# A change to a kernel

A Trainium2 kernel in raw Bass. Each change is traced through the code before it is run; then its result is given, and at the end why.

## The inputs

From the reference program:

~~~python
kernel_name = 'mk_seq_preln_d1_jaxref_r4_e9ffb5'
~~~

The reference program's inputs, by name, type and shape:

~~~text
L0_attn_x: float32 [2, 2048, 256]
L0_attn_Wq: float32 [256, 256]
L0_attn_bq: float32 [256]
L0_attn_Wk: float32 [256, 256]
L0_attn_bk: float32 [256]
L0_attn_Wv: float32 [256, 256]
L0_attn_bv: float32 [256]
L0_attn_Wo: float32 [256, 256]
L0_attn_bo: float32 [256]
L0_attn_decay_params: float32 [16, 2]
L0_attn_mix_weights: float32 [16, 2]
L0_ffn_W1: float32 [1024, 256]
L0_ffn_b1: float32 [1024]
L0_ffn_W2: float32 [256, 1024]
L0_ffn_b2: float32 [256]
~~~

## The kernel

This version passes the check below. Parts that the changes do not touch are left out, as marked.

~~~python
from contextlib import ExitStack
import concourse.bass as bass
from concourse import mybir
F32 = mybir.dt.float32
F16 = mybir.dt.float16
ALU = mybir.AluOpType
ACT = mybir.ActivationFunctionType
AX = mybir.AxisListType
P = 128
BATCH, SEQ, EMBED = 2, 2048, 256
HEADS, HEAD_DIM, DECAYS = 16, 16, 2
FF = 4 * EMBED
EC = EMBED // P
FC = FF // P
BLOCKS = SEQ // P
PAIRS = HEADS // 2
STEPS = BATCH * PAIRS
GROUP = 512
TILES = GROUP // P
GROUPS = BATCH * SEQ // GROUP
HALF = SEQ // 2
LEVELS = (1024, 512, 256, 128)
RAW = len(LEVELS)
ROWS = DECAYS * HEAD_DIM
STACK = 3 * ROWS
MAXROWS = 2
SCALE = 32.0
W_SCALE = 64.0
MAXUNIT = 1024.0
LN_EPS = 1e-5
Q_EPS = 1e-5
QUADS = 16
def lead(ap, n):
    p, x = ap.shape
    return ap.unsqueeze(1).broadcast_to([p, n, x])
# ... lines 36 to 58 left out
class PairBuilder:
    CHUNKS = 2 * (RAW + 1)
# ... lines 61 to 67 left out
        self.qk_in = sem("qk_in")
        self.decayed_ready, self.hi_ready, self.lo_ready = sem("decayed_ready"), sem("hi_ready"), sem("lo_ready")
    LOADS = 6
    def load(self, sp, pair):
        half = P // 2
        q_rows = self.scr["q"].rearrange("n b m (h r) t -> (b m h) r n t", r=ROWS)[pair]
        sp.dma_start(self.qk[0:half], q_rows).then_inc(self.qk_in, QUADS)
        k_rows = self.scr["k"].rearrange("b m (h r) t -> (b m h) r t", r=ROWS)[pair]
        sp.dma_start(self.qk[half:P], k_rows.unsqueeze(1).broadcast_to([ROWS, DECAYS, SEQ])
                     ).then_inc(self.qk_in, QUADS)
        factors = self.scr["table"].rearrange("(h s) n x -> h s n x", s=2)[pair % PAIRS]
        for k in range(2):
            for s in range(2):
                first = k * half + s * ROWS
                sp.dma_start(self.table[first:first + ROWS],
                             factors[s].unsqueeze(0).broadcast_to([HEAD_DIM, DECAYS, 2 * HALF])
                             ).then_inc(self.qk_in, QUADS)
    def loaded(self, builds):
        return self.LOADS * QUADS * (builds + 1)
    def at(self, c):
        return (RAW if c < 2 else (c - 2) // 2), c % 2
# ... lines 89 to 93 left out
    def factors(self, level, side):
        hs = LEVELS[level]
        part = self.table[:, 2 * HALF - hs:2 * HALF] if side == 0 else self.table[:, 0:hs]
        return lead(part, HALF // hs)
# ... lines 98 to 102 left out
    def multiply(self, c):
        level, side = self.at(c)
        self.nc.gpsimd.tensor_tensor(self.source(c), self.half_view(self.qk[:], level, side),
                                     self.factors(level, side), ALU.mult).then_inc(self.decayed_ready, 1)
    def cast(self, act, c, builds):
        level, side = self.at(c)
        if level < RAW:
            act.wait_ge(self.decayed_ready, (self.CHUNKS - 2) * builds + c - 1)
        self.nc.scalar.copy(self.half_view(self.hi[:, level], level, side), self.source(c)).then_inc(self.hi_ready, 1)
    def rest(self, eng, ops, c, builds):
        level, side = self.at(c)
        eng.wait_ge(self.hi_ready, self.CHUNKS * builds + c + 1)
        ops.tensor_tensor(self.half_view(self.lo[:, level], level, side), self.source(c),
                                     self.half_view(self.hi[:, level], level, side), ALU.subtract).then_inc(self.lo_ready, 1)
def token_block(nc, a, keep, builder, scr):
    ident, wot = keep["ident"], keep["wot"]
    with ExitStack() as ctx:
        def sb(name, shape, dt=F32):
            return ctx.enter_context(nc.sbuf_tensor(name, shape, dt))
        def sem(name):
            return ctx.enter_context(nc.semaphore(name))
# ... lines 124 to 157 left out
        turn = ctx.enter_context(nc.psum_tensor("turn", [P, EC, GROUP], F32))
        v_bank = ctx.enter_context(nc.psum_tensor("v_bank", [P, 2, 512], F32))
        qk_bank = ctx.enter_context(nc.psum_tensor("qk_bank", [P, 4, GROUP], F32))
# ... lines 161 to 176 left out
        DVE_STEPS = 3
        STORES = 1 + 2 + 2 * DECAYS
        HALF_GROUPS = GROUPS // BATCH
# ... lines 180 to 182 left out
        def _(sp):
            def load_x(g, u):
                sp.dma_start(x[:, u], x_groups[g]).then_inc(x_loaded[u], QUADS)
            def store(b, at, kb, g, u, x_after=True, first_pair=False):
                sp.wait_ge(v_taken, 2 * g + 4)
                sp.dma_start(scr["v"][b].rearrange("h p k c -> p h k c")[:, :, bass.ds(kb, TILES)],
                             v_out[:, u]).then_inc(stored[u], QUADS)
                if x_after:
                    sp.wait_ge(turned, g + 3)
                    load_x(g + 3, 1 - u)
                if first_pair:
                    builder.load(sp, 0)
                sp.wait_ge(q_taken, 2 * g + 4)
                sp.wait_ge(k_taken, 2 * g + 4)
                for m in range(2):
                    sp.dma_start(scr["k"][b, m, :, bass.ds(at, GROUP)], k_out[:, u, m, :]).then_inc(stored[u], QUADS)
                for m in range(2):
                    for n in range(DECAYS):
                        sp.dma_start(scr["q"][n, b, m, :, bass.ds(at, GROUP)],
                                     q_out[:, u, m, n, :]).then_inc(stored[u], QUADS)
            load_x(0, 0)
            for m, (name, chunks) in enumerate((("W1", FC), ("W2", EC))):
                sp.dma_start(w_rows[:, m].rearrange("p (c e) -> p c e", c=chunks),
                             a[name].rearrange("(c p) e -> p c e", p=P)).then_inc(ffn_w_in, QUADS)
            for m, name in ((2, "Wv"), (1, "Wk"), (0, "Wq"), (3, "Wo")):
                sp.dma_start(wn[:, m], a[name].rearrange("(c p) e -> p c e", p=P)).then_inc(w_in, QUADS)
            load_x(1, 1)
            for u in range(2):
                sp.sem_inc(stored[u], STORES * QUADS)
            sp.wait_ge(turned, 2)
            load_x(2, 0)
            with sp.Fori(0, HALF_GROUPS // 2) as i:
                for u in range(2):
                    g = 2 * i + u
                    store(0, i * (2 * GROUP) + u * GROUP, i * (2 * TILES) + u * TILES, g, u)
            sp.wait_ge(tables_out, 2 * QUADS)
            for u in range(2):
                sp.wait_ge(stored[u], (HALF_GROUPS // 2 + 1) * STORES * QUADS)
            for g in range(HALF_GROUPS, GROUPS):
                u = g % 2
                at = (g - HALF_GROUPS) * GROUP
                store(1, at, at // P, g, u, x_after=g + 3 < GROUPS, first_pair=g == HALF_GROUPS)
            for u in range(2):
                sp.wait_ge(stored[u], (GROUPS // 2 + 1) * STORES * QUADS)
# ... lines 227 to 229 left out
            def then(ins):
                steps[0] += 1
                ins.then_inc(pool_step, 1)
                pool.wait_ge(pool_step, steps[0])
# ... lines 234 to 303 left out
                def step(ins):
                    taken[0] += 1
                    ins.then_inc(dve_step, 1)
                    dve.wait_ge(dve_step, DVE_STEPS * g + taken[0])
# ... lines 308 to 380 left out
        def _(act):
# ... lines 382 to 392 left out
            act.dma_start(keep["b1_col"][:], a["b1"].rearrange("(c p) -> p c", p=P),
                          allow_slow_non_contiguous=True).then_inc(later_in, QUADS)
            def root(g):
                act.wait_ge(sqrt_in, g + 1)
                nc.scalar.activation(rstd[:], rstd[:], ACT.Sqrt).then_inc(sqrt_out, 1)
# ... lines 398 to 415 left out
            root(1)
            def body(g, u, more, casts=()):
                if more >= 1:
                    x_t_of(g + 1, 1 - u)
                if more >= 2:
                    root(g + 2)
                for c in casts:
                    if c == 0:
                        act.wait_ge(builder.qk_in, builder.loaded(0))
                    builder.cast(act, c, 0)
                act.wait_ge(stored[u], STORES * QUADS * (g // 2 + 1))
# ... lines 427 to 443 left out
        def _(pe):
            def turn_x(g, u):
                pe.wait_ge(hat_done, g + 1)
                pe.wait_ge(xt_dve, g + 1)
                pe.wait_ge(xt_act, g + 1)
                for c in range(EC):
                    for t in range(TILES):
                        last = nc.tensor.transpose(turn[:, c, t * P:(t + 1) * P], x[:, u, t, c * P:(c + 1) * P], ident[:])
                last.then_inc(turned, 1)
            def turn_w(m):
                for ec in range(EC):
                    for fc in range(EC):
                        last = nc.tensor.transpose(qk_bank[:, m, (ec * EC + fc) * P:(ec * EC + fc + 1) * P],
                                                   wn[:, m, fc, ec * P:(ec + 1) * P], ident[:])
                last.then_inc(w_turned, 1)
            pe.sem_inc(turned, 1)
            pe.sem_inc(qk_done, 8)
            pe.wait_ge(ident_done, 1)
            turn_x(0, 0)
            pe.wait_ge(w_in, 4 * QUADS)
            for m in (2, 1, 0, 3):
                turn_w(m)
            pe.wait_ge(sums_ready, 2)
            nc.tensor.matmul(v_bank[:, 0, 0:2], ones[:], abs_sum[:], start=True, stop=True).then_inc(total_ready, 1)
            pe.wait_ge(w_taken, 4)
            pe.wait_ge(w_lo_ready, 3)
            pe.wait_ge(cuts_ready, 1)
            def body(g, u, more):
                pe.wait_ge(xt_dve, g + 2)
                pe.wait_ge(xt_act, g + 2)
                pe.wait_ge(v_taken, 2 * g + 2)
                parts = [(c, x_part, w_part) for c in range(EC)
                         for x_part, w_part in ((xt_hi, w_hi), (xt_lo, w_hi), (xt_hi, w_lo))]
                for t in range(TILES):
                    for j, (c, x_part, w_part) in enumerate(parts):
                        last = nc.tensor.matmul(v_bank[:, t // 2, (t % 2) * EMBED:(t % 2 + 1) * EMBED],
                                                x_part[:, u, c, t * P:(t + 1) * P], w_part[:, 2, c],
                                                start=(j == 0), stop=(j == len(parts) - 1), skip_group_check=True)
                    if t % 2:
                        last.then_inc(v_done, 1)
                if more >= 1:
                    turn_x(g + 1, 1 - u)
                for k, (w, m) in enumerate(((1, 0), (1, 1), (0, 0), (0, 1))):
                    if k == 0:
                        pe.wait_ge(k_taken, 2 * g + 2)
                    if k == 2:
                        pe.wait_ge(q_taken, 2 * g + 2)
                    for j, (c, x_part, w_part) in enumerate(parts):
                        last = nc.tensor.matmul(qk_bank[:, k], w_part[:, w, c, m * P:(m + 1) * P], x_part[:, u, c],
                                                start=(j == 0), stop=(j == len(parts) - 1))
                    last.then_inc(qk_done, 1)
            for_groups(pe, body)
SLOTS = BLOCKS * 2
UNIT_SLOTS = BLOCKS // 2
UNITS = 4
LEAD = UNIT_SLOTS + 4
RING = 3
ITEMS = 4
RED_SLOT, TURN_SLOT = 4, 5
RING_STEP = ITEMS * SLOTS + UNITS
AHEAD_ITEMS = ITEMS * LEAD + 1
EXPS = 2 * SLOTS
def ring_item(slot, k):
    turns = sum(1 for s in range(min(slot, 0), max(slot, 0)) if s % UNIT_SLOTS == TURN_SLOT and s >= 1 - UNIT_SLOTS)
    return ITEMS * slot + k + (turns if slot > 0 else -turns)
def score_parts(block, side):
    at = block * P
    parts = []
    for level, hs in enumerate(LEVELS):
        mate = (at // hs) ^ 1
        for col in range(mate * hs, (mate + 1) * hs, min(hs, 512)):
            parts.append((level, col, min(hs, 512)))
    parts.append((RAW, at, P))
    return [p for p in parts if side is None or p[1] // HALF == side]
def attention_block(nc, keep, builder, scr):
    ident = keep["ident"]
    with ExitStack() as ctx:
        def sb(name, shape, dt=F32):
            return ctx.enter_context(nc.sbuf_tensor(name, shape, dt))
        def sem(name):
            return ctx.enter_context(nc.semaphore(name))
# ... lines 525 to 530 left out
        part_max = sb("part_max", [P, 2, UNIT_SLOTS, 5])
# ... lines 532 to 538 left out
        tile = [ctx.enter_context(nc.psum_tensor(f"tile{t}", [P, 2, 512], F32)) for t in range(2)]
        ring = ctx.enter_context(nc.psum_tensor("ring", [P, RING, 512], F32))
        acc = ctx.enter_context(nc.psum_tensor("acc", [P, 512], F32))
# ... lines 542 to 545 left out
        ring_free = sem("ring_free")
        acc_full, acc_free = sem("acc_full"), sem("acc_free")
        out_stored = [sem(f"out_stored{h}") for h in range(2)]
        blocks_seen = sem("blocks_seen")
        max_ready, max_seen = sem("max_ready"), sem("max_seen")
        repeated_ready = sem("repeated_ready")
        rows_ready, rows_in = sem("rows_ready"), sem("rows_in")
        diag_ready = sem("diag_ready")
        stack_free = [sem(f"stack_free{h}") for h in range(2)]
        raw_in = [sem(f"raw_in{h}") for h in range(2)]
        k_in = [[sem(f"k_in{h}_{x}") for x in range(2)] for h in range(2)]
        q_in = [[sem(f"q_in{h}_{x}") for x in range(2)] for h in range(2)]
        mask_in = [sem(f"mask_in{h}") for h in range(2)]
        v_in = [sem(f"v_in{h}") for h in range(2)]
        qk_in, lo_ready = builder.qk_in, builder.lo_ready
        unit_ready, const_ready = sem("unit_ready"), sem("const_ready")
        LO_ROWS = RAW * UNIT_SLOTS
        CHUNKS = builder.CHUNKS
        PART_DMAS = 3
# ... lines 565 to 571 left out
        hi_slot = (0, 1, 4, 5, 7, 8, 10, 12, 14, 15)
        @block.sync
        def _(sp):
            def load_part(h, k, done, level, count, first, columns):
                row = (2 * k + h) * ROWS
                hi, lo = builder.hi, builder.lo
                for j, part in enumerate((hi, lo, hi) if k else (hi, hi, lo)):
# ... lines 579 to 583 left out
                    else:
                        dst = q_stack[h][j * ROWS:(j + 1) * ROWS, :, level]
                    sp.dma_start(dst, src).then_inc(done, QUADS)
            def load_raw(h, builds):
                sp.wait_ge(lo_ready, CHUNKS * (builds - 1) + 2)
                for k in range(2):
                    load_part(h, k, raw_in[h], RAW, 1, 0, SEQ)
            def load_q(h, half):
                load_part(h, 0, q_in[h][half], 0, RAW, half * HALF, HALF)
            def load_k(h, levels=(0, 1)):
                for x in levels:
                    load_part(h, 1, k_in[h][x], 2 * x, 2, 0, SEQ)
            def load_v(h, pair):
                sp.dma_start(v_ones[h][:], scr["v"].rearrange("b (h s) p k c -> (b h) s p k c", s=2)[pair, h]
                             ).then_inc(v_in[h], QUADS)
            def load_mask(h, pair):
                sp.dma_start(mask[h][:], masks[pair % PAIRS, h]
                             ).then_inc(mask_in[h], QUADS)
            def store_max_rows(h, half, count):
                sp.wait_ge(rows_ready, count)
                sp.dma_start(q_stack[h][STACK:STACK + MAXROWS, half, 0:RAW],
                             max_rows[:]).then_inc(rows_in, QUADS)
            def store_out(i, u):
                sp.wait_ge(acc_free, UNITS * i + u + 2)
                h, half = u // 2, u % 2
                row = (i // PAIRS) * HEADS + i * 2 + (half * HEADS + h)
                sp.dma_start(scr["out"].rearrange("b f h r t -> (b f h) r t")[row], heads_out[:, u % 2]
                             ).then_inc(out_stored[u % 2], QUADS)
# ... lines 612 to 616 left out
            load_q(0, 1)
            load_v(0, 0)
            load_raw(1, 1)
            load_q(1, 0)
            builder.load(sp, 1)
            store_max_rows(0, 0, 1)
            with sp.Fori(0, STEPS) as i:
                sp.wait_ge(stack_free[1], i + 1)
                load_k(1)
                load_q(1, 1)
                sp.wait_ge(acc_free, UNITS * i + 1)
                load_v(1, i)
                store_max_rows(0, 1, UNITS * i + 2)
                sp.wait_ge(blocks_seen, SLOTS * i + BLOCKS + 1)
                load_mask(0, (i + 1) % STEPS)
                load_raw(0, i + 2)
                store_out(i, 0)
                store_max_rows(1, 0, UNITS * i + 3)
                sp.wait_ge(lo_ready, CHUNKS * (i + 1) + 6)
                sp.wait_ge(stack_free[0], i + 1)
                load_k(0, levels=(0,))
                sp.wait_ge(lo_ready, CHUNKS * (i + 2))
                load_q(0, 0)
                load_k(0, levels=(1,))
                load_q(0, 1)
                store_out(i, 1)
                load_v(0, (i + 1) % STEPS)
                store_max_rows(1, 1, UNITS * i + 4)
                builder.load(sp, (i + 2) % STEPS)
                sp.wait_ge(blocks_seen, SLOTS * i + 2 * BLOCKS + 1)
                load_mask(1, (i + 1) % STEPS)
                load_raw(1, i + 2)
                store_out(i, 2)
                load_q(1, 0)
                store_max_rows(0, 0, UNITS * i + 5)
                store_out(i, 3)
            for h in range(2):
                sp.wait_ge(out_stored[h], (2 * STEPS + 1) * QUADS)
                sp.wait_ge(mask_in[h], QUADS * (STEPS + 1))
                sp.wait_ge(raw_in[h], 2 * PART_DMAS * QUADS * (STEPS + 1))
                sp.wait_ge(q_in[h][0], PART_DMAS * QUADS * (STEPS + 1))
                for done in (q_in[h][1], k_in[h][0], k_in[h][1]):
                    sp.wait_ge(done, PART_DMAS * QUADS * (STEPS + 1 - h))
            sp.wait_ge(v_in[0], QUADS * (STEPS + 1))
            sp.wait_ge(v_in[1], QUADS * STEPS)
            sp.wait_ge(qk_in, builder.loaded(STEPS + 1))
            sp.wait_ge(rows_in, QUADS * (UNITS * STEPS + 1))
        @block.gpsimd
        def _(pool):
            def level_free(level, builds):
                for h in range(2):
                    for done in (q_in[h][0], q_in[h][1], k_in[h][level // 2]):
                        pool.wait_ge(done, PART_DMAS * QUADS * builds)
            def free(c, builds):
                level, side = builder.at(c)
                if side == 0 and level != 3:
                    level_free(level, builds)
                if c == 2:
                    pool.wait_ge(qk_in, builder.loaded(builds))
                pool.wait_ge(lo_ready, CHUNKS * builds + max(c - 1, 2))
            def diag_minus_max(h, half, count):
                pool.wait_ge(max_ready, count)
                part = diag[h][:, half * UNIT_SLOTS:(half + 1) * UNIT_SLOTS]
                nc.gpsimd.tensor_tensor(part, part, row_max[:, half].unsqueeze(2).broadcast_to([P, UNIT_SLOTS, P]),
                                        ALU.subtract).then_inc(diag_ready, 1)
            pool.sem_inc(diag_ready, 1)
            diag_minus_max(0, 0, 1)
            with pool.Fori(0, STEPS) as i:
                for u in range(1, UNITS + 1):
                    for step, c in pool_steps[u - 1]:
                        if step == "product":
                            free(c, i + 1)
                            builder.multiply(c)
                        else:
                            builder.rest(pool, nc.gpsimd, c, i + 1)
                    diag_minus_max((u // 2) % 2, u % 2, UNITS * i + u + 1)
        @block.scalar
        def _(act):
            def cast(c, builds):
                if c == 0:
                    act.wait_ge(qk_in, builder.loaded(builds))
                    for h in range(2):
                        act.wait_ge(raw_in[h], 2 * PART_DMAS * QUADS * builds)
                builder.cast(act, c, builds)
            act.sem_inc(acc_free, 1)
            for h in range(2):
                act.sem_inc(out_stored[h], QUADS)
            act.wait_ge(unit_ready, 1)
            for h in range(2):
                rows = k_stack[h][STACK:STACK + MAXROWS, 0:RAW].rearrange("p l x -> p (l x)")
                nc.scalar.copy(rows, unit[STACK:STACK + MAXROWS].broadcast_to([MAXROWS, RAW * SEQ])
                               ).then_inc(const_ready, 1)
            def repeat_max(par, count):
                act.wait_ge(max_ready, count)
                nc.scalar.copy(max_repeated[:], row_max[:, par].unsqueeze(1).broadcast_to([P, MAXROWS * RAW, UNIT_SLOTS])
                               ).then_inc(repeated_ready, 1)
            nc.scalar.activation(warm[:], ident[:, 0:1], ACT.Exp)
            repeat_max(0, 1)
            act.sem_inc(exp_done, 2)
            with act.Fori(0, STEPS) as i:
                def take_unit(u):
                    act.wait_ge(acc_full, UNITS * i + u + 1)
                    act.wait_ge(out_stored[u % 2], QUADS * (2 * i + u // 2 + 1))
                    nc.scalar.copy(heads_out[:, u % 2], acc[:]).then_inc(acc_free, 1)
                for s in range(SLOTS):
                    act.wait_ge(probs_used, s + 1)
                    for t in (2 * s, 2 * s + 1):
                        if s % UNIT_SLOTS == TURN_SLOT and t % 2:
                            u = s // UNIT_SLOTS + 1
                            repeat_max(u % 2, UNITS * i + u + 1)
                        act.wait_ge(tile_full, t + 1)
                        nc.scalar.activation(probs[:, t % 4], tile[t % 2][:].rearrange("p a b -> p (a b)"), ACT.Exp,
                                             scale=1.0 / (SCALE * SCALE * HEAD_DIM ** 0.5)).then_inc(exp_done, 1)
                    if s % UNIT_SLOTS == 0 and s > 0:
                        take_unit(s // UNIT_SLOTS - 1)
                    for c in range(CHUNKS):
                        if hi_slot[c] == s:
                            cast(c, i + 1)
                take_unit(UNITS - 1)
                act.drain()
                act.sem_inc(probs_used, -SLOTS)
                act.sem_inc(tile_full, -EXPS)
        @block.vector
        def _(dve):
            def ring_bank(n):
                return ring[:, n % RING]
            def max_block(slot, b, i):
                h, q = b // BLOCKS % 2, b % BLOCKS
                out = part_max[:, b // UNIT_SLOTS % 2, b % UNIT_SLOTS]
                for k in range(ITEMS):
                    n = ring_item(slot, k)
                    if q == 0 and k == ITEMS - 1:
                        dve.wait_ge(mask_in[h], QUADS * (i + 1 + b // SLOTS))
                    dve.wait_ge(ring_full, n + AHEAD_ITEMS + 1)
                    if k < ITEMS - 1:
                        nc.vector.tensor_reduce(out[:, k:k + 1], ring_bank(n), AX.X, ALU.max).then_inc(ring_free, 1)
                        continue
                    nc.vector.tensor_reduce(out[:, 3:4], ring_bank(n)[:, 0:3 * P], AX.X,
                                            ALU.max).then_inc(blocks_seen, 1)
                    nc.vector.tensor_tensor_reduce(out=diag[h][:, q], in0=ring_bank(n)[:, 3 * P:4 * P], in1=mask[h][:],
                                                   scale=1.0, scalar=-3.0e38, op0=ALU.mult, op1=ALU.max,
                                                   accum_out=out[:, 4:5]).then_inc(ring_free, 1)
            def finish_max(par, seen, count):
                dve.wait_ge(blocks_seen, seen)
                if count is not None:
                    dve.wait_ge(diag_ready, count)
                nc.vector.tensor_reduce(row_max[:, par], part_max[:, par], AX.X, ALU.max).then_inc(max_ready, 1)
            def split_max(slot, unit_count):
                n = ring_item(slot, ITEMS)
                dve.wait_ge(ring_full, n + AHEAD_ITEMS + 1)
                if unit_count is not None:
                    dve.wait_ge(rows_in, QUADS * unit_count)
                src = ring_bank(n)[0:MAXROWS * LO_ROWS, 0:P]
                nc.vector.tensor_scalar(max_rows[:], src, -1.0 / MAXUNIT, None, ALU.mult).then_inc(max_seen, 1)
                dve.wait_ge(max_seen, (unit_count if unit_count is not None else 0) + 1)
                nc.vector.scalar_tensor_tensor(out=max_rows[LO_ROWS:], in0=src[LO_ROWS:], scalar=-1.0 / MAXUNIT,
                                               in1=max_rows[LO_ROWS:], op0=ALU.mult,
                                               op1=ALU.subtract).then_inc(rows_ready, 1)
                nc.vector.tensor_copy(scrap[:], src[0:UNIT_SLOTS, 0:1]).then_inc(ring_free, 1)
            nc.vector.memset(unit[:], MAXUNIT).then_inc(unit_ready, 1)
            for s in range(-LEAD, 0):
                max_block(s, s + LEAD, 0)
                if s % UNIT_SLOTS == RED_SLOT and s + LEAD >= UNIT_SLOTS:
                    finish_max(0, s + LEAD + 1, None)
                if s % UNIT_SLOTS == TURN_SLOT and s + LEAD >= UNIT_SLOTS:
                    split_max(s, None)
            with dve.Fori(0, STEPS) as i:
                for s in range(SLOTS):
                    max_block(s, s + LEAD, i)
                    u = s // UNIT_SLOTS + 1
                    if s % UNIT_SLOTS == RED_SLOT:
                        finish_max(u % 2, SLOTS * i + s + LEAD + 1, UNITS * i + u)
                    if s % UNIT_SLOTS == TURN_SLOT:
                        split_max(s, UNITS * i + u)
                dve.drain()
                dve.sem_inc(ring_full, -RING_STEP)
        @block.tensor
        def _(pe):
            def max_scores(slot, b, ks, i):
                h, q = b // BLOCKS % 2, b % BLOCKS
                q0 = q * P % HALF
                parts = score_parts(q, None)
                banks = [[parts[0]], [parts[1]], [parts[2]], parts[3:]]
                for k in ks:
                    n = ring_item(slot, k)
                    if n + AHEAD_ITEMS - RING + 1 > 0:
                        pe.wait_ge(ring_free, n + AHEAD_ITEMS - RING + 1)
                    need = {(0, 0): (k_in[h][0], q_in[h][0]), (0, 3): (k_in[h][1],),
                            (UNIT_SLOTS, 0): (q_in[h][1],)}.get((q, k), ())
                    for done in need:
                        pe.wait_ge(done, PART_DMAS * QUADS * (i + 1 + b // SLOTS))
                    if (q, k) == (0, 3):
                        pe.wait_ge(raw_in[h], 2 * PART_DMAS * QUADS * (i + 1 + b // SLOTS))
                    col = 0
                    for j, (level, first, width) in enumerate(banks[k]):
                        last = nc.tensor.matmul(ring[:, n % RING, col:col + width],
                                                q_stack[h][0:STACK, q // UNIT_SLOTS, level, q0:q0 + P],
                                                k_stack[h][0:STACK, level, first:first + width],
                                                start=(j == 0), stop=True, skip_group_check=True)
                        col += width
                    last.then_inc(ring_full, 1)
            def turn_max(slot, count):
                n = ring_item(slot, ITEMS)
                pe.wait_ge(ring_free, n + AHEAD_ITEMS - RING + 1)
                pe.wait_ge(repeated_ready, count)
                nc.tensor.transpose(ring[0:MAXROWS * LO_ROWS, n % RING, 0:P],
                                    max_repeated[:].rearrange("p r b -> p (r b)"), ident[:]).then_inc(ring_full, 1)
            def scores(t):
                u, kb = t // BLOCKS, t % BLOCKS
                h, half = u // 2, u % 2
                pe.wait_ge(exp_done, t + 1)
                started = set()
                for level, first, width in score_parts(kb, half):
                    col = first - half * HALF
                    bank, at = col // 512, col % 512
                    out = tile[t % 2][:, bank, at:at + width]
                    if level == RAW:
                        last = nc.tensor.matmul(out, diag[h][:, kb], ident[:], is_transpose=True,
                                                start=bank not in started, stop=True, skip_group_check=True)
                    else:
                        last = nc.tensor.matmul(out, k_stack[h][:, level, kb * P:(kb + 1) * P],
                                                q_stack[h][:, half, level, col:col + width],
                                                start=bank not in started, stop=True, skip_group_check=True)
                    started.add(bank)
                last.then_inc(tile_full, 1)
            def products(j):
                u = j // UNIT_SLOTS
                h = u // 2
                for par in range(2):
                    t = 2 * j + par
                    pe.wait_ge(exp_done, t + 3)
                    for qt in range(2):
                        row = (2 * par + qt) * ROWS
                        last = nc.tensor.matmul(acc[row:row + ROWS], v_ones[h][:, t % BLOCKS],
                                                probs[:, t % 4, qt * 512:(qt + 1) * 512],
                                                start=(j % UNIT_SLOTS == 0), stop=(j % UNIT_SLOTS == UNIT_SLOTS - 1),
                                                skip_group_check=True)
                        if j % (2 * UNIT_SLOTS) == 2 * UNIT_SLOTS - 1 and (par, qt) == (0, 0):
                            last.then_inc(stack_free[h], 1)
                        if j % UNIT_SLOTS == UNIT_SLOTS - 1 and (par, qt) == (0, 1):
                            last.then_inc(probs_used, 1)
                last.then_inc(acc_full if j % UNIT_SLOTS == UNIT_SLOTS - 1 else probs_used, 1)
            pe.sem_inc(probs_used, 2)
            pe.sem_inc(stack_free[1], 1)
            for s in range(-LEAD, 0):
                max_scores(s, s + LEAD, range(ITEMS), 0)
                if s % UNIT_SLOTS == TURN_SLOT and s + LEAD >= UNIT_SLOTS:
                    turn_max(s, 1)
            pe.wait_ge(const_ready, 2)
            with pe.Fori(0, STEPS) as i:
                for s in range(SLOTS):
                    if s % UNIT_SLOTS == 0:
                        u = s // UNIT_SLOTS
                        pe.wait_ge(rows_in, QUADS * (UNITS * i + u + 1))
                        pe.wait_ge(diag_ready, UNITS * i + u + 2)
                    scores(2 * s)
                    max_scores(s, s + LEAD, (0, 1), i)
                    scores(2 * s + 1)
                    if s == SLOTS - 1:
                        products(s - 1)
                    max_scores(s, s + LEAD, (2, 3), i)
                    j = s if s == SLOTS - 1 else s - 1
                    if j >= 0:
                        if j % UNIT_SLOTS == 0:
                            pe.wait_ge(acc_free, UNITS * i + j // UNIT_SLOTS + 1)
                        if j % (2 * UNIT_SLOTS) == 0:
                            pe.wait_ge(v_in[j // (2 * UNIT_SLOTS)], QUADS * (i + 1))
                        products(j)
                    if s % UNIT_SLOTS == TURN_SLOT:
                        turn_max(s, UNITS * i + s // UNIT_SLOTS + 2)
                pe.drain()
                pe.sem_inc(exp_done, -EXPS)
                pe.sem_inc(ring_free, -RING_STEP)
def ffn_block(nc, a, keep, scr, out):
    ident, wot, ternary = keep["ident"], keep["wot"], keep["ternary"]
    PART = HEADS * GROUP // P
    with ExitStack() as ctx:
        def sb(name, shape, dt=F32):
            return ctx.enter_context(nc.sbuf_tensor(name, shape, dt))
        def sem(name):
            return ctx.enter_context(nc.semaphore(name))
# ... lines 898 to 921 left out
        up = ctx.enter_context(nc.psum_tensor("up", [P, 2, GROUP], F32))
        attn = ctx.enter_context(nc.psum_tensor("attn", [P, TILES, EMBED], F32))
        turn = ctx.enter_context(nc.psum_tensor("turn2", [P, EC, GROUP], F32))
        down = ctx.enter_context(nc.psum_tensor("down", [P, TILES, EMBED], F32))
        loaded = [sem(f"loaded{u}") for u in range(2)]
# ... lines 927 to 937 left out
        W_BANKS = 4
        LOADS = 2 * EC + 1
        TURN_AT = 6
        DVE_STEPS = 4
        LOOPED = GROUPS - 2
# ... lines 943 to 947 left out
        def w_bank(q):
            q = q % W_BANKS
            return up[:, q] if q < 2 else down[:, 2 * (q - 2):2 * (q - 1)].rearrange("p t e -> p (t e)")
        @block.sync
        def _(sp):
            def load_p_sums(pair, u):
                for r in range(2):
                    sp.dma_start(p_sums_in[:, u, r], p_scr[pair, u, r].rearrange("h (j x) -> h j x", x=PART)
                                 ).then_inc(p_sums_loaded[u], QUADS)
            def load(pair, u):
                for c in range(EC):
                    for r in range(2):
                        sp.dma_start(sums_in[:, u, c, r], out_scr[pair, u, c, r]).then_inc(loaded[u], QUADS)
                sp.dma_start(x_in[:, u], x_groups[pair * 2 + u]).then_inc(loaded[u], QUADS)
            def store_inverse(g):
                sp.wait_ge(inv_ready, g + 1)
                sp.dma_start(scr["inv"][g], inv[:]).then_inc(inv_stored, QUADS)
            def spread_inverse(g, u):
                sp.wait_ge(inv_stored, (g + 1) * QUADS)
                rows = scr["inv"][g].rearrange("(c h j) x -> c h (j x)", c=EC, h=HEADS // EC)
                for c in range(EC):
                    sp.dma_start(inv_all[:, u, c], rows[c].unsqueeze(1).broadcast_to([HEADS // EC, HEAD_DIM, GROUP])
                                 ).then_inc(inv_in[u], QUADS)
            def body(pair, u, load_next=True):
                g = pair * 2 + u
                if load_next:
                    sp.wait_ge(heads_ready, g + 1)
                    sp.wait_ge(x_bias_ready, g + 1)
                    load_p_sums(pair + 1, u)
                    load(pair + 1, u)
                    store_inverse(g + 2)
                    spread_inverse(g + 2, u)
                sp.wait_ge(result_ready, g + 2)
                sp.dma_start(out_groups[g], result[:, u]).then_inc(stored[u], QUADS)
            for u in range(2):
                sp.sem_inc(stored[u], QUADS)
            for u in range(2):
                load_p_sums(0, u)
            store_inverse(0)
            load(0, 0)
            spread_inverse(0, 0)
            store_inverse(1)
            load(0, 1)
            spread_inverse(1, 1)
            with sp.Fori(0, LOOPED // 2) as i:
                for u in range(2):
                    body(i, u)
            for u in range(2):
                body(LOOPED // 2, u, load_next=False)
            for u in range(2):
                sp.wait_ge(stored[u], (GROUPS // 2 + 1) * QUADS)
        @block.gpsimd
        def _(pool):
            def add_out_bias(g, u):
                pool.wait_ge(loaded[u], LOADS * QUADS * (g // 2 + 1))
                nc.gpsimd.tensor_tensor(x_bias[:], x_in[:, u], lead(keep["bo_all"][:], TILES), ALU.add
                                        ).then_inc(x_bias_ready, 1)
            def add_ffn_bias(g, u, seen):
                pool.wait_ge(y_ready, g + 1)
                pool.wait_ge(result_ready, seen)
                nc.gpsimd.tensor_tensor(y_bias[:, u], y[:], lead(keep["b2_all"][:], TILES), ALU.add
                                        ).then_inc(y_bias_ready, 1)
            def body(g, u, more):
                if more:
                    add_out_bias(g + 1, 1 - u)
                for f in range(FC):
                    pool.wait_ge(h_hi_ready, FC * g + f + 1)
                    nc.gpsimd.tensor_tensor(h_lo[:, f], hidden[:, f], h_hi[:, f], ALU.subtract).then_inc(h_lo_ready, 1)
                if more:
                    add_ffn_bias(g + 1, 1 - u, g + 1)
            add_out_bias(0, 0)
            add_ffn_bias(0, 0, 1)
            for_groups(pool, body)
        @block.scalar
        def _(act):
            def root(g):
                act.wait_ge(sqrt_in, g + 1)
                nc.scalar.activation(rstd[:], rstd[:], ACT.Sqrt).then_inc(sqrt_out, 1)
            def split_z(g):
                act.wait_ge(turned, g + 1)
                nc.scalar.copy(z_hi[:], turn[:]).then_inc(z_hi_ready, 1)
            def body(g, u, more):
                for f in range(FC):
                    act.wait_ge(up_done, FC * g + f + 1)
                    nc.scalar.activation(hidden[:, f], up[:, f % 2], ACT.Relu, bias=keep["b1_col"][:, f:f + 1]
                                         ).then_inc(up_taken, 1)
                if more:
                    root(g + 1)
                    split_z(g + 1)
            act.sem_inc(up_taken, 1)
            for q in range(2 * W_BANKS):
                act.wait_ge(w_turned, q + 1)
                out = (w1t[:, q // 2, (q % 2) * 512:(q % 2 + 1) * 512] if q < 4 else
                       w2t[:, 2 * (q - 4):2 * (q - 4) + 2, :].rearrange("p c e -> p (c e)"))
                nc.scalar.copy(out, w_bank(q)).then_inc(w_taken, 1)
            root(0)
            split_z(0)
            for_groups(act, body)
        @block.vector
        def _(dve):
            def divide(g, u):
                dve.wait_ge(inv_in[u], EC * QUADS * (g // 2 + 1))
                dve.wait_ge(loaded[u], LOADS * QUADS * (g // 2 + 1))
                nc.vector.tensor_tensor(sums[:], sums_in[:, u, :, 0], sums_in[:, u, :, 1], ALU.add).then_inc(dve_step, 1)
                dve.wait_ge(dve_step, DVE_STEPS * g + 1)
                nc.vector.tensor_tensor(heads[:], sums[:], inv_all[:, u], ALU.mult).then_inc(heads_ready, 1)
            def invert(g, u, previous_store):
                dve.wait_ge(p_sums_loaded[u], 2 * QUADS * (g // 2 + 1))
                if previous_store:
                    dve.wait_ge(inv_stored, QUADS * g)
                nc.vector.tensor_tensor(p_sums[:], p_sums_in[:, u, 0], p_sums_in[:, u, 1], ALU.add).then_inc(p_sums_added, 1)
                dve.wait_ge(p_sums_added, g + 1)
                nc.vector.reciprocal(inv[:], p_sums[:]).then_inc(inv_ready, 1)
            def residual(g, first=False):
                dve.wait_ge(attn_done, g + 1)
                dve.wait_ge(x_bias_ready, g + 1)
                if not first:
                    dve.wait_ge(y_bias_ready, g)
                nc.vector.tensor_tensor(y[:], attn[:], x_bias[:], ALU.add).then_inc(y_ready, 1)
                dve.wait_ge(y_ready, g + 1)
                taken = [1]
                def step(ins):
                    taken[0] += 1
                    ins.then_inc(dve_step, 1)
                    dve.wait_ge(dve_step, DVE_STEPS * g + taken[0])
                normalize(nc, dve, y, z, stats, mv, rstd, spare, step, sqrt_in, sqrt_out, g + 1,
                          lambda ins: ins.then_inc(z_ready, 1))
            def rest_z(g):
                dve.wait_ge(z_hi_ready, g + 1)
                nc.vector.tensor_tensor(z_lo[:], turn[:], z_hi[:], ALU.subtract).then_inc(z_lo_ready, 1)
            def body(g, u, more):
                if more:
                    divide(g + 1, 1 - u)
                for f in range(FC):
                    dve.wait_ge(up_taken, FC * g + f + 2)
                    nc.vector.tensor_copy(h_hi[:, f], hidden[:, f]).then_inc(h_hi_ready, 1)
                if more:
                    residual(g + 1)
                if more == 2:
                    invert(g + 2, u, True)
                if more:
                    rest_z(g + 1)
                dve.wait_ge(down_done, g + 1)
                dve.wait_ge(y_bias_ready, g + 1)
                dve.wait_ge(stored[u], QUADS * (g // 2 + 1))
                nc.vector.tensor_tensor(result[:, u], down[:], y_bias[:, u], ALU.add).then_inc(result_ready, 1)
            dve.sem_inc(result_ready, 1)
            invert(0, 0, False)
            invert(1, 1, True)
            divide(0, 0)
            residual(0, first=True)
            rest_z(0)
            for_groups(dve, body)
# ... lines 1101 to 1162 left out
INPUTS = {"x": "L0_attn_x", "Wq": "L0_attn_Wq", "bq": "L0_attn_bq", "Wk": "L0_attn_Wk", "bk": "L0_attn_bk",
# ... lines 1164 to 1166 left out
def build(nc, a, out):
    scr = {
        "inv": nc.dram_tensor("inv_scratch", [GROUPS, P, HEADS * GROUP // P], F32).ap(),
        "q": nc.dram_tensor("q_scratch", [DECAYS, BATCH, 2, P, SEQ], F32).ap(),
        "k": nc.dram_tensor("k_scratch", [BATCH, 2, P, SEQ], F32).ap(),
        "v": nc.dram_tensor("v_scratch", [BATCH, HEADS, P, BLOCKS, ROWS], F32).ap(),
        "table": nc.dram_tensor("table_scratch", [HEADS, DECAYS, 2 * HALF], F32).ap(),
        "hat": nc.dram_tensor("hat_scratch", [HEADS, P, 2 * P], F32).ap(),
        "out": nc.dram_tensor("out_scratch", [BATCH, 2, HEADS, P, GROUP], F32).ap(),
    }
    with ExitStack() as ctx:
        def sb(name, shape, dt=F32):
            return ctx.enter_context(nc.sbuf_tensor(name, shape, dt))
# ... lines 1180 to 1183 left out
        with ExitStack() as scores:
            builder = PairBuilder(nc, scr, lambda name, shape, dt=F32: scores.enter_context(nc.sbuf_tensor(name, shape, dt)),
                                  lambda name: scores.enter_context(nc.semaphore(name)))
# ... lines 1187 to 1189 left out
def kernel(**inputs):
# ... lines 1191 to 1195 left out
    for short, name in INPUTS.items():
        array = np.ascontiguousarray(inputs[name])
        arrays[f"in_{short}"] = array
        a[short] = nc.dram_tensor(f"in_{short}", array.shape, mybir.dt.from_np(array.dtype), kind="ExternalInput").ap()
    out = nc.dram_tensor("out", (BATCH, SEQ, EMBED), F32, kind="ExternalOutput").ap()
# ... lines 1201 to 1204 left out
~~~

## The check

Each version is built for the chip and then run in the instruction-level simulator with its race detector on. The run must end, and the outputs must be finite and agree with the reference within bounds. A version can fail by a data race, a semaphore race, a deadlock, NaN or inf, wrong values, a read of memory that it has not written, or a refusal by the build. The simulator fills memory that was never written with NaN and refuses most reads of bytes that still belong to an earlier tile.

## Change 1, to the kernel above

~~~diff
--- before.py
+++ after.py
@@ -620,47 +620,53 @@
             load_q(1, 0)
             builder.load(sp, 1)
             store_max_rows(0, 0, 1)
-            with sp.Fori(0, STEPS) as i:
+            def step(i, more):
                 sp.wait_ge(stack_free[1], i + 1)
                 load_k(1)
                 load_q(1, 1)
                 sp.wait_ge(acc_free, UNITS * i + 1)
                 load_v(1, i)
                 store_max_rows(0, 1, UNITS * i + 2)
-                sp.wait_ge(blocks_seen, SLOTS * i + BLOCKS + 1)
-                load_mask(0, (i + 1) % STEPS)
-                load_raw(0, i + 2)
+                if more:
+                    sp.wait_ge(blocks_seen, SLOTS * i + BLOCKS + 1)
+                    load_mask(0, i + 1)
+                    load_raw(0, i + 2)
                 store_out(i, 0)
                 store_max_rows(1, 0, UNITS * i + 3)
-                sp.wait_ge(lo_ready, CHUNKS * (i + 1) + 6)
-                sp.wait_ge(stack_free[0], i + 1)
-                load_k(0, levels=(0,))
-                sp.wait_ge(lo_ready, CHUNKS * (i + 2))
-                load_q(0, 0)
-                load_k(0, levels=(1,))
-                load_q(0, 1)
+                if more:
+                    sp.wait_ge(lo_ready, CHUNKS * (i + 1) + 6)
+                    sp.wait_ge(stack_free[0], i + 1)
+                    load_k(0, levels=(0,))
+                    sp.wait_ge(lo_ready, CHUNKS * (i + 2))
+                    load_q(0, 0)
+                    load_k(0, levels=(1,))
+                    load_q(0, 1)
                 store_out(i, 1)
-                load_v(0, (i + 1) % STEPS)
+                if more:
+                    load_v(0, i + 1)
                 store_max_rows(1, 1, UNITS * i + 4)
-                builder.load(sp, (i + 2) % STEPS)
-                sp.wait_ge(blocks_seen, SLOTS * i + 2 * BLOCKS + 1)
-                load_mask(1, (i + 1) % STEPS)
-                load_raw(1, i + 2)
+                if more:
+                    builder.load(sp, (i + 2) % STEPS)
+                    sp.wait_ge(blocks_seen, SLOTS * i + 2 * BLOCKS + 1)
+                    load_mask(1, i + 1)
+                    load_raw(1, i + 2)
                 store_out(i, 2)
-                load_q(1, 0)
-                store_max_rows(0, 0, UNITS * i + 5)
+                if more:
+                    load_q(1, 0)
+                    store_max_rows(0, 0, UNITS * i + 5)
                 store_out(i, 3)
+            with sp.Fori(0, STEPS - 1) as i:
+                step(i, True)
+            step(STEPS - 1, False)
             for h in range(2):
                 sp.wait_ge(out_stored[h], (2 * STEPS + 1) * QUADS)
-                sp.wait_ge(mask_in[h], QUADS * (STEPS + 1))
-                sp.wait_ge(raw_in[h], 2 * PART_DMAS * QUADS * (STEPS + 1))
-                sp.wait_ge(q_in[h][0], PART_DMAS * QUADS * (STEPS + 1))
-                for done in (q_in[h][1], k_in[h][0], k_in[h][1]):
-                    sp.wait_ge(done, PART_DMAS * QUADS * (STEPS + 1 - h))
-            sp.wait_ge(v_in[0], QUADS * (STEPS + 1))
-            sp.wait_ge(v_in[1], QUADS * STEPS)
-            sp.wait_ge(qk_in, builder.loaded(STEPS + 1))
-            sp.wait_ge(rows_in, QUADS * (UNITS * STEPS + 1))
+                sp.wait_ge(mask_in[h], QUADS * STEPS)
+                sp.wait_ge(raw_in[h], 2 * PART_DMAS * QUADS * STEPS)
+                for done in (*q_in[h], *k_in[h]):
+                    sp.wait_ge(done, PART_DMAS * QUADS * STEPS)
+                sp.wait_ge(v_in[h], QUADS * STEPS)
+            sp.wait_ge(qk_in, builder.loaded(STEPS))
+            sp.wait_ge(rows_in, QUADS * UNITS * STEPS)
         @block.gpsimd
         def _(pool):
             def level_free(level, builds):
@@ -681,7 +687,7 @@
                                         ALU.subtract).then_inc(diag_ready, 1)
             pool.sem_inc(diag_ready, 1)
             diag_minus_max(0, 0, 1)
-            with pool.Fori(0, STEPS) as i:
+            with pool.Fori(0, STEPS - 1) as i:
                 for u in range(1, UNITS + 1):
                     for step, c in pool_steps[u - 1]:
                         if step == "product":
@@ -690,6 +696,8 @@
                         else:
                             builder.rest(pool, nc.gpsimd, c, i + 1)
                     diag_minus_max((u // 2) % 2, u % 2, UNITS * i + u + 1)
+            for u in range(1, UNITS):
+                diag_minus_max((u // 2) % 2, u % 2, UNITS * (STEPS - 1) + u + 1)
         @block.scalar
         def _(act):
             def cast(c, builds):
@@ -713,7 +721,7 @@
             nc.scalar.activation(warm[:], ident[:, 0:1], ACT.Exp)
             repeat_max(0, 1)
             act.sem_inc(exp_done, 2)
-            with act.Fori(0, STEPS) as i:
+            def step(i, more):
                 def take_unit(u):
                     act.wait_ge(acc_full, UNITS * i + u + 1)
                     act.wait_ge(out_stored[u % 2], QUADS * (2 * i + u // 2 + 1))
@@ -721,8 +729,8 @@
                 for s in range(SLOTS):
                     act.wait_ge(probs_used, s + 1)
                     for t in (2 * s, 2 * s + 1):
-                        if s % UNIT_SLOTS == TURN_SLOT and t % 2:
-                            u = s // UNIT_SLOTS + 1
+                        u = s // UNIT_SLOTS + 1
+                        if s % UNIT_SLOTS == TURN_SLOT and t % 2 and (more or u < UNITS):
                             repeat_max(u % 2, UNITS * i + u + 1)
                         act.wait_ge(tile_full, t + 1)
                         nc.scalar.activation(probs[:, t % 4], tile[t % 2][:].rearrange("p a b -> p (a b)"), ACT.Exp,
@@ -730,12 +738,15 @@
                     if s % UNIT_SLOTS == 0 and s > 0:
                         take_unit(s // UNIT_SLOTS - 1)
                     for c in range(CHUNKS):
-                        if hi_slot[c] == s:
+                        if more and hi_slot[c] == s:
                             cast(c, i + 1)
                 take_unit(UNITS - 1)
+            with act.Fori(0, STEPS - 1) as i:
+                step(i, True)
                 act.drain()
                 act.sem_inc(probs_used, -SLOTS)
                 act.sem_inc(tile_full, -EXPS)
+            step(STEPS - 1, False)
         @block.vector
         def _(dve):
             def ring_bank(n):
@@ -780,16 +791,23 @@
                     finish_max(0, s + LEAD + 1, None)
                 if s % UNIT_SLOTS == TURN_SLOT and s + LEAD >= UNIT_SLOTS:
                     split_max(s, None)
-            with dve.Fori(0, STEPS) as i:
+            def step(i, more):
                 for s in range(SLOTS):
-                    max_block(s, s + LEAD, i)
+                    if more or s + LEAD < SLOTS:
+                        max_block(s, s + LEAD, i)
                     u = s // UNIT_SLOTS + 1
+                    if not more and u == UNITS:
+                        continue
                     if s % UNIT_SLOTS == RED_SLOT:
-                        finish_max(u % 2, SLOTS * i + s + LEAD + 1, UNITS * i + u)
+                        seen = s + LEAD + 1 if more else min(s + LEAD + 1, SLOTS)
+                        finish_max(u % 2, SLOTS * i + seen, UNITS * i + u)
                     if s % UNIT_SLOTS == TURN_SLOT:
                         split_max(s, UNITS * i + u)
+            with dve.Fori(0, STEPS - 1) as i:
+                step(i, True)
                 dve.drain()
                 dve.sem_inc(ring_full, -RING_STEP)
+            step(STEPS - 1, False)
         @block.tensor
         def _(pe):
             def max_scores(slot, b, ks, i):
@@ -863,18 +881,21 @@
                 if s % UNIT_SLOTS == TURN_SLOT and s + LEAD >= UNIT_SLOTS:
                     turn_max(s, 1)
             pe.wait_ge(const_ready, 2)
-            with pe.Fori(0, STEPS) as i:
+            def step(i, more):
                 for s in range(SLOTS):
+                    ahead = more or s + LEAD < SLOTS
                     if s % UNIT_SLOTS == 0:
                         u = s // UNIT_SLOTS
                         pe.wait_ge(rows_in, QUADS * (UNITS * i + u + 1))
                         pe.wait_ge(diag_ready, UNITS * i + u + 2)
                     scores(2 * s)
-                    max_scores(s, s + LEAD, (0, 1), i)
+                    if ahead:
+                        max_scores(s, s + LEAD, (0, 1), i)
                     scores(2 * s + 1)
                     if s == SLOTS - 1:
                         products(s - 1)
-                    max_scores(s, s + LEAD, (2, 3), i)
+                    if ahead:
+                        max_scores(s, s + LEAD, (2, 3), i)
                     j = s if s == SLOTS - 1 else s - 1
                     if j >= 0:
                         if j % UNIT_SLOTS == 0:
@@ -882,11 +903,14 @@
                         if j % (2 * UNIT_SLOTS) == 0:
                             pe.wait_ge(v_in[j // (2 * UNIT_SLOTS)], QUADS * (i + 1))
                         products(j)
-                    if s % UNIT_SLOTS == TURN_SLOT:
+                    if s % UNIT_SLOTS == TURN_SLOT and (more or s + UNIT_SLOTS < SLOTS):
                         turn_max(s, UNITS * i + s // UNIT_SLOTS + 2)
+            with pe.Fori(0, STEPS - 1) as i:
+                step(i, True)
                 pe.drain()
                 pe.sem_inc(exp_done, -EXPS)
                 pe.sem_inc(ring_free, -RING_STEP)
+            step(STEPS - 1, False)
 def ffn_block(nc, a, keep, scr, out):
     ident, wot, ternary = keep["ident"], keep["wot"], keep["ternary"]
     PART = HEADS * GROUP // P
~~~

### Trace

1. The diff, hunk by hunk.
 - SP: the loop body becomes `step(i, more)`, looped for i = 0..14, then called with i = 15 and `more=False`. Mask, raw, h = 0 loads, `builder.load`, `load_q(1, 0)` and the last `store_max_rows` are dropped from step 15. The final waits shrink.
 - Pool: 15 looped trips, then three `diag_minus_max` calls.
 - ScalarE: step 15 has no `cast`, no `repeat_max` for u = 4 and no semaphore decrement.
 - VectorE: step 15 skips `max_block` for s >= 20, clips `seen`, and skips `finish_max`/`split_max` for u = 4. It touches `part_max`, `row_max`, `blocks_seen` and `ring_full`.
 - TensorE: step 15 skips `max_scores` for s >= 20 and the turn at slot 29. It touches `ring`, `ring_free` and `ring_full`.

2. Constants: STEPS = 16, SLOTS = 32, UNIT_SLOTS = 8, UNITS = 4, LEAD = 12, ITEMS = 4, RING = 3, AHEAD_ITEMS = 49, RING_STEP = 132.

3. Do SP's final totals match?
 - `q_in[0][*]` and `q_in[1][0]` get one load before the loop (partly left out for h = 0, implied by the old final count) and 15 in it: 16. `q_in[1][1]` and `k_in[1][*]` get 16 unconditional loads. `k_in[0][*]` get 1 + 15.
 - `raw_in` and `mask_in` are 1 + 15, `v_in[0]` is 1 + 15, and `v_in[1]` is 16.
 - `qk_in` has the token block's load, one before the loop and 15: 17 loads, which is `loaded(16)`.
 - `rows_in` has 1 + 4·15 + 3 = 64 = UNITS·STEPS.
 All agree.

4. Is the data for step 15 built? Build 15 is made by Pool and ScalarE in trip 14 (`i + 1`). SP waits `lo_ready >= CHUNKS * 16` in trip 14 before the h = 0 reloads, and `load_k(1)`, `load_q(1, 1)` of step 15 come later on SP. `builder.load(sp, (14 + 2) % 16)` overwrites `qk` with unused pair 0 data after that same wait, when multiply, cast and subtract of build 15 are done. Pool's `level_free(level, 15)` needs 15 rounds on each semaphore, and the h = 1 ones arrive in trip 14. No removed load is needed.

5. Removed `stack_free[0]` wait: it guarded only the h = 0 reload, which went with it. `stack_free[1] >= 16` in step 15 is met by the initial 1 plus 15 products. Closed.

6. Pool and maxima counts. `max_ready` is 1 before the loop, +60, +3 = 64. Pool's last calls ask 62, 63, 64. `diag_ready` is 1 + 1 + 60 + 3 = 65, and TensorE's largest wait is 60 + 3 + 2 = 65. ScalarE's three `repeat_max` calls ask 62, 63, 64. These agree.

7. ScalarE leaves `probs_used` and `tile_full` undecremented only after step 15, and TensorE likewise `exp_done`. Entry values for step 15 are the same as for any trip, since trip 14 still subtracts. The block allocates its own `ring_free` and no later reader of it is printed.

8. Does VectorE's clipped `seen` give the same order? Before step 15, `blocks_seen` is 12 + 480 = 492.
 - s = 4: block 16 has been reduced, giving 497 = 480 + 17. The unit read is blocks 8–15. The wait is met by block 16's `tensor_reduce`, which follows block 15's `tensor_tensor_reduce` in the FIFO.
 - s = 12: 505 = 480 + 25, one block past the unit again.
 - s = 20, old code: `seen` = 33, met by block 32's reduce, which comes after block 31's `tensor_tensor_reduce`.
 - s = 20, new code: `min(33, 32)` = 32, total 512. That value is produced by block 31's `.then_inc(blocks_seen, 1)`, attached to the reduce into `out[:, 3:4]`. The next instruction, `tensor_tensor_reduce(... accum_out=out[:, 4:5]).then_inc(ring_free, 1)`, is issued after it and does not increment `blocks_seen`.

9. What does `finish_max(1, 512, 63)` read? u = 3 gives par 1. Block 31 writes `part_max[:, 31 // 8 % 2, 31 % 8]` = `part_max[:, 1, 7]`, column 4. `finish_max` reads all of `part_max[:, 1]`, including it. Since `max_block` is skipped at s = 20, no data instruction of VectorE lies between the write and the read.

10. Could another wait close it? `dve.wait_ge(diag_ready, 63)` is met by Pool's u = 1 call of step 15 (2 + 60 + 1), which waits `max_ready >= 62`, from slot 4. It says nothing of block 31's last instruction. VectorE itself never waits on `ring_free`. `dve.drain()` runs only in the looped trips. The Trainium skill's VectorE page states that the automatic DRAIN between operations does not make a same-engine read after write safe without a semaphore; a short statistic was read stale. So the `accum_out` write and the `finish_max` read are unordered: a race on `part_max`.

11. Do ring numbers survive the skipped slots? The prologue makes 49 items. In step 15, slots 0–19 make 80 items and turns at 5 and 13 make 2, so both counters reach at most 49 + 82 = 131 before slot 21.
 - Turn at slot 21: the condition 21 + 8 < 32 holds. `ring_item(21, 4)` = 84 + 4 + 2 = 90. TensorE waits `ring_free >= 90 + 49 - 3 + 1 = 137`.
 - VectorE's `split_max(21, 63)` waits `ring_full >= 90 + 49 + 1 = 140`.
 - The eight items of slots 20 and 21 are never made, yet the index counts them. 131 cannot become 137, so TensorE stops, and VectorE waits on TensorE. SP, Pool and ScalarE then starve too.
 For slot 13 the index is 52 + 4 + 1 = 57, TensorE's wait is 104, and all items exist; that turn is fine.

12. Which comes first? VectorE reaches `finish_max` at slot 20 right after block 31. It needs only `blocks_seen` 512 and `diag_ready` 63, both available without the slot-21 turn. The hang arises at TensorE's and VectorE's slot 21, afterwards. Both are structural on every schedule; the missing order is met earlier, and the detector is on.

13. Forecast: the peeled last step should be stopped by the unordered `part_max` access between the last `tensor_tensor_reduce` and `finish_max` at slot 20. If that were not reported, the run would hang at the slot-21 turn, on 137 against 131. A pass is very unlikely, and the main doubt is between those two.

Verdict before the run: it fails with a data race (chance of passing: 2 in 100).

### Result

The version failed with a data race.

~~~text
RaceCondition: Single-core race (core 0)
READ(part_max) without proper synchronization with prior op WRITE(part_max) which is DVE instruction #3519, but this READ is only synchronized with DVE instructions through #3518.
Prior Instruction I-2652 : DVE TENSOR_TENSOR_REDUCE_MULT_MAX out=[dt.float32@diag1_set+1920:[[2048, 128], [1, 128]], dt.float32@part_max_set+79:[[80, 128], [1, 1]]] in=[dt.float32@ring_set+384:[[1536, 128], [1, 128]], dt.float32@mask1_set:[[128, 128], [1, 128]], -300000000000000000000000000000000000000, 1] isa_opcode=174 verify=True op_name=TENSOR_TENSOR_REDUCE_MULT_MAX rd1_en=True subdim=0 shape=CustomDveShape.TTSS imm2=0.0 row=1 perf_max=0 stateful=False 
Current Instruction I-2655 : DVE TensorReduce wait:S[diag_ready]>=63 out=[dt.float32@row_max_set+8:[[16, 128], [1, 8]]] in=[dt.float32@part_max_set+40:[[80, 128], [5, 8], [1, 5]]] op=AluOpType.max axis=AxisListType.X  update:S[max_ready]++1
Current Instruction Traceback:
  File 
~~~

## Trying a fix

Steps 8 to 10 found this: the READ of part_max is I-2655, `finish_max` at slot 20 (`diag_ready` 63); the WRITE is #3519, block 31's `accum_out`; 512 covers only #3518. A later counted VectorE instruction must supply order. Step 11's slot-21 numbering is mended too.

~~~diff
--- before.py
+++ after.py
@@ -800,8 +800,9 @@
                         continue
                     if s % UNIT_SLOTS == RED_SLOT:
-                        seen = s + LEAD + 1 if more else min(s + LEAD + 1, SLOTS)
-                        finish_max(u % 2, SLOTS * i + seen, UNITS * i + u)
+                        if not more and s + LEAD >= SLOTS:
+                            nc.vector.memset(scrap[:], 0.0).then_inc(blocks_seen, 1)
+                        finish_max(u % 2, SLOTS * i + s + LEAD + 1, UNITS * i + u)
                     if s % UNIT_SLOTS == TURN_SLOT:
-                        split_max(s, UNITS * i + u)
+                        split_max(s if more else min(s, SLOTS - LEAD - 1), UNITS * i + u)
             with dve.Fori(0, STEPS - 1) as i:
                 step(i, True)
@@ -905,5 +906,5 @@
                         products(j)
                     if s % UNIT_SLOTS == TURN_SLOT and (more or s + UNIT_SLOTS < SLOTS):
-                        turn_max(s, UNITS * i + s // UNIT_SLOTS + 2)
+                        turn_max(s if more else min(s, SLOTS - LEAD - 1), UNITS * i + s // UNIT_SLOTS + 2)
             with pe.Fori(0, STEPS - 1) as i:
                 step(i, True)
~~~

The `memset` follows block 31's last write and raises `blocks_seen` to 513, which `finish_max` now awaits, so that write is covered. At slot 21 both engines use `ring_item(19, 4)` = 82: TensorE waits for 129 of 131 releases, VectorE for the 132nd item. The other counts agree. The remaining risk is the undrained end of the peeled step and the left-out shape of `scrap`; a pass is likely. Chance of passing: 88 in 100.

The patched version passed the check.

The run passed and reports neither the race nor a stop at slot 21; the patched version was not run on a chip. The patch cures the race and keeps the peeled step, for one extra `memset`. The renumbering of slot 21 was not tested alone. "must supply order" is too strong: the write's own `.then_inc(ring_free, 1)` could be awaited too. The shape of `scrap` rests on left-out lines.

## Why change 1 failed

The rule that decides the case is that a later read on the same engine, with no explicit drain between, needs a wait on a completion that covers the write. It is in the message and in the Trainium skill's VectorE page. Before the change the wait at slot 20 asked for 513, which block 32's reduce supplied from behind block 31's last write.

The second rule is that a ring index counts only items that are made, because both engines turn it into a count to wait for. Before the change slots 20 and 21 made their eight items.

The page measured stale same-engine reads on trn2 without a semaphore, so a chip gives no guarantee here either. This exact pair was not run on one. By the code's counts, a chip run of the failing version would also stop at the slot-21 turn.

The trace in hindsight. Steps 8 to 10 decided the race.

Step 4 has two false details. It puts the wait `lo_ready` >= CHUNKS * 16 before the h = 0 reloads, but in trip 14 `load_raw(0, i + 2)` and `load_k(0, levels=(0,))` are issued before it, behind `lo_ready` >= CHUNKS * 15 + 2 and CHUNKS * 15 + 6. The other is "the h = 1 ones arrive in trip 14". For `q_in[1][0]` round 15 is issued at the end of trip 13 (1 + 14 loads); only `q_in[1][1]` and `k_in[1]` get theirs in trip 14. Its conclusion stands.

Step 3 rested partly on left-out loads.

Step 11's hang, 137 against 131, recounts correctly, but no run reached it unpatched. Its list of starved engines is wrong about Pool in this block: Pool's last call asks `max_ready` >= 64, which `finish_max` at slot 20 supplies, so Pool finishes its part there. In the patched version TensorE waits for 129 at that turn, and VectorE for 132, which the turn itself supplies.

To carry over. When a last loop trip is peeled and its look-ahead work dropped, check whether each clipped wait was met by an instruction of the dropped work, and whether the new count covers the last write read. Recount every index that assumes the dropped items exist.
